# A change to a kernel

A Trainium2 kernel in Tile for eight cores. Each change is traced through the code before it is run; then its result is given, and at the end why.

## The inputs

From the reference program:

~~~python
kernel_name = 'mk_adaln_d1_jaxref_r8_f9d887'
~~~

The reference program's inputs, by name, type and shape, before any split over the cores:

~~~text
L0_attn_x: bfloat16 [4, 1024, 256]
L0_attn_Wq: bfloat16 [256, 256]
L0_attn_Wk: bfloat16 [256, 64]
L0_attn_Wv: bfloat16 [256, 64]
L0_attn_Wout: bfloat16 [256, 256]
L0_ffn_gate_w: bfloat16 [64, 256]
L0_ffn_gate_bias: bfloat16 [64]
L0_ffn_w1: bfloat16 [64, 64, 256]
L0_ffn_w2: bfloat16 [64, 256, 64]
L0_ffn_shared_up: bfloat16 [256, 256]
L0_ffn_shared_down: bfloat16 [256, 256]
L0_c: bfloat16 [4, 256]
L0_wmod: bfloat16 [256, 1536]
~~~

## The kernel

This version passes the check below.

~~~python
import numpy as np
from contextlib import ExitStack
import concourse.bass as bass
import concourse.tile as tile
from concourse import mybir
from ml_dtypes import bfloat16 as npbf16
BF = mybir.dt.bfloat16
F32 = mybir.dt.float32
ACT = mybir.ActivationFunctionType
ALU = mybir.AluOpType
def input_shard_spec():
    return {
        "L0_attn_x": (("core_a", "core_b"), None, None),
        "L0_c": (("core_a", "core_b"), None),
    }
def _consts():
    ident = np.eye(128, dtype=np.float32)
    rot = np.zeros((128, 128), np.float32)
    sel = np.zeros((128, 128), np.float32)
    e16 = np.zeros((128, 128), np.float32)
    for kh in range(4):
        o = 32 * kh
        for d in range(8):
            rot[o + d + 8, o + d] = -1.0
            rot[o + d, o + d + 8] = 1.0
        sel[o + 16, kh] = 1.0
        e16[0, o + 16] = 1.0
    frac = np.arange(0, 16, 2, dtype=np.float32) / np.float32(16)
    ts = np.float32(10000.0) ** frac
    ang = np.arange(1024, dtype=np.float32)[:, None] * (np.float32(1.0) / ts)[None, :]
    cs = np.zeros((128, 2, 1024), np.float32)
    for kh in range(4):
        for d in range(16):
            cs[32 * kh + d, 0] = np.cos(ang[:, d % 8])
            cs[32 * kh + d, 1] = np.sin(ang[:, d % 8])
        cs[32 * kh + 16, 0] = 1.0
    cs2 = np.stack([cs, np.concatenate([cs[:, :, 512:], cs[:, :, :512]], axis=2)], axis=0)
    aug = np.arange(128) % 32 == 16
    onesk = np.ones((128, 128), np.float32)
    onesk[aug, :] = 0.0
    onesk[:, aug] = 0.0
    pack = np.concatenate([ident, rot, sel, e16, onesk], axis=1).astype(npbf16)
    epsc = np.zeros((128, 7), np.float32)
    epsc[:, 0] = 1e-5
    epsc[:, 1] = 1e-6
    epsc[:, 2] = np.where(aug, 1.0, 1e-6)
    epsc[:, 3] = np.where((np.arange(128) // 32) % 2 == 0, 0.0, -30000.0)
    epsc[:, 4] = np.where((np.arange(128) // 32) % 2 == 1, 0.0, -30000.0)
    epsc[:, 5] = (np.arange(128) // 32) % 2 == 0
    epsc[:, 6] = (np.arange(128) // 32) % 2 == 1
    ex = np.zeros((64, 32, 2, 64), np.float32)
    for e in range(64):
        ex[e, e % 32, e // 32, :] = 1.0
    return ident, pack, cs2.reshape(2 * 128, 2048).astype(npbf16), epsc, ex.reshape(64, 4096).astype(npbf16)
def kernel(tc, ins, outs):
    nc = tc.nc
    P = 128
    x, c_in = ins["L0_attn_x"], ins["L0_c"]
    out = outs[0]
    ident_np, pack_np, cs_np, eps_np, ex_np = _consts()
    ident32_d = nc.inline_tensor(ident_np, name="ident32")
    pack_d = nc.inline_tensor(pack_np, name="packc")
    cs_d = nc.inline_tensor(cs_np, name="cossin")
    eps_d = nc.inline_tensor(eps_np, name="epsc")
    ex_d = nc.inline_tensor(ex_np, name="expand")
    E = mybir.EngineType
    nc.scalar.preload_act_table_set("natural_log_exp_and_others")
    pid = nc.sync.partition_id()
    half = pid % 2
    with ExitStack() as es:
        cp = es.enter_context(tc.tile_pool(name="const", bufs=1))
        wk = es.enter_context(tc.tile_pool(name="work", bufs=2))
        pp = es.enter_context(tc.tile_pool(name="probs", bufs=4))
        dr = es.enter_context(tc.tile_pool(name="dram", bufs=2, space=bass.MemoryType.DRAM))
        psS = es.enter_context(tc.psum_pool(name="psS", bufs=2))
        psA = es.enter_context(tc.psum_pool(name="psA", bufs=1))
        psH = es.enter_context(tc.psum_pool(name="psH", bufs=1))
        psY = es.enter_context(tc.psum_pool(name="psY", bufs=1))
        psM = es.enter_context(tc.psum_pool(name="psM", bufs=1))
        bank = {"a": psA, "h": psH, "y": psY, "m": psM}
        def ps(tag, shape, dt, name):
            return bank[tag].tile(shape, dt, name=name, tag=tag)
        es.enter_context(tc.manual_schedule(engines={E.PE, E.Activation, E.DVE, E.Pool, E.SP}))
        mm = nc.tensor.matmul
        cT = cp.tile([P, 2], BF, name="cT")
        with nc.allow_non_contiguous_dma(reason="tiny"):
            nc.scalar.dma_start(out=cT[:], in_=c_in[0, :].rearrange("(k p) -> p k", p=P))
        wmod = cp.tile([P, 2, 1536], BF, name="wmod")
        wmv = ins["L0_wmod"].rearrange("(k p) m -> p k m", p=P)
        nc.scalar.dma_start(out=wmod[:, :, 0:512], in_=wmv[:, :, 0:512])
        eps = cp.tile([P, 7], F32, name="eps")
        nc.scalar.dma_start(out=eps[:], in_=eps_d[:, :])
        xt = cp.tile([P, 8, 256], BF, name="xt")
        nc.sync.dma_start(out=xt[:, 0:4, :], in_=x[0, bass.ds(half * 512, 512), :].rearrange("(t p) c -> p t c", p=P))
        nc.sync.dma_start(out=xt[:, 4:8, :], in_=x[0, bass.ds((1 - half) * 512, 512), :].rearrange("(t p) c -> p t c", p=P))
        pack = cp.tile([P, 640], BF, name="pack")
        nc.sync.dma_start(out=pack[:], in_=pack_d[:, :])
        ident, rot, sel, e16, onesk = (pack[:, 128 * i : 128 * i + 128] for i in range(5))
        wkv = cp.tile([P, 2, 2, 64], BF, name="wkv")
        nc.sync.dma_start(out=wkv[:, :, 0, :], in_=ins["L0_attn_Wk"].rearrange("(k p) m -> p k m", p=P))
        wqn = cp.tile([P, 2, 256], BF, name="wqn")
        nc.sync.dma_start(out=wqn[:], in_=ins["L0_attn_Wq"].rearrange("(k p) m -> p k m", p=P))
        cs = cp.tile([P, 2, 1024], BF, name="cs")
        nc.sync.dma_start(out=cs[:].rearrange("p a b -> p (a b)"), in_=cs_d[bass.ds(half * 128, 128), :])
        nc.sync.dma_start(out=wkv[:, :, 1, :], in_=ins["L0_attn_Wv"].rearrange("(k p) m -> p k m", p=P))
        nc.sync.dma_start(out=wmod[:, :, 512:1536], in_=wmv[:, :, 512:1536])
        wo = cp.tile([P, 4, 256], BF, name="wo")
        wo_v = ins["L0_attn_Wout"].rearrange("(kh g d) c -> kh d g c", kh=4, g=4)
        ones = cp.tile([P, 512], BF, name="ones")
        nc.vector.memset(ones[:], 1.0)
        wt_ = psS.tile([P, 2, 512], F32, name="warmup", tag="s")
        def warm(n, w=None):
            for _ in range(n):
                mm(wt_[:, 0, :] if w is None else w, lhsT=ones[:, 0:128], rhs=ones[:], start=True, stop=True)
        wkp = cp.tile([P, 2, 2, 4, 32], BF, name="wkp")
        nc.vector.memset(wkp[:], 0.0)
        wq = cp.tile([P, 2, 2, 4, 4, 32], BF, name="wq")
        nc.vector.memset(wq[:], 0.0)
        nc.vector.memset(wo[:], 0.0)
        va = cp.tile([P, 8, 4, 32], BF, name="va")
        nc.gpsimd.memset(va[:], 1.0)
        for kh in range(4):
            nc.sync.dma_start(out=wo[32 * kh : 32 * kh + 16, :, :], in_=wo_v[kh])
        w2n = [wk.tile([P, 32, 128], BF, name=f"w2n{i}", tag="sqb") for i in range(2)]
        w2v = ins["L0_ffn_w2"].rearrange("e (p t) i -> p e (t i)", t=2)
        for q in range(4):
            nc.sync.dma_start(out=w2n[q // 2][:, 16 * (q % 2) : 16 * (q % 2) + 16, :], in_=w2v[:, 16 * q : 16 * q + 16, :])
        ident32 = cp.tile([P, 128], F32, name="ident32")
        nc.sync.dma_start(out=ident32[:], in_=ident32_d[:, :])
        bias = cp.tile([P, 64], BF, name="bias")
        nc.sync.dma_start(out=bias[:], in_=ins["L0_ffn_gate_bias"][:].partition_broadcast(P))
        w1T = cp.tile([P, 2, 34 * 128], BF, name="w1T")
        w2T = cp.tile([P, 34, 2, 128], BF, name="w2T")
        gwT = cp.tile([P, 2, 64], BF, name="gwT")
        sdT = cp.tile([P, 2, 256], BF, name="sdT")
        nc.sync.dma_start_transpose(out=gwT[:], in_=ins["L0_ffn_gate_w"][:, :])
        w1f = ins["L0_ffn_w1"].rearrange("e i h -> (e i) h")
        for q in range(4):
            nc.sync.dma_start_transpose(out=w1T[:, :, q * 1024 : (q + 1) * 1024], in_=w1f[q * 1024 : (q + 1) * 1024, :])
        nc.sync.dma_start_transpose(out=w1T[:, :, 4096:4352], in_=ins["L0_ffn_shared_up"][:, :])
        nc.sync.dma_start_transpose(out=sdT[:], in_=ins["L0_ffn_shared_down"][:, :])
        ex = cp.tile([64, 32, 128], BF, name="ex")
        nc.sync.dma_start(out=ex[:].rearrange("p a b -> p (a b)"), in_=ex_d[:, :])
        wkv_k = wkv[:, :, 0, :].rearrange("p k (h d) -> p k h d", h=4)
        nc.gpsimd.tensor_copy(wkp[:, :, 0, :, 0:16], wkv_k)
        nc.gpsimd.tensor_copy(wkp[:, :, 1, :, 8:16], wkv_k[:, :, :, 0:8])
        nc.gpsimd.tensor_scalar(wkp[:, :, 1, :, 0:8], wkv_k[:, :, :, 8:16], -1.0, None, op0=ALU.mult)
        sce = cp.tile([P, 2], F32, name="sce")
        nc.scalar.activation(sce[:], cT[:], ACT.Exp, scale=-1.0)
        wqv = [wqn[:, k, :].rearrange("p (h g d) -> p g h d", h=4, g=4) for k in range(2)]
        for k in range(2):
            nc.scalar.copy(wq[:, k, 0, :, :, 0:16], wqv[k])
            nc.gpsimd.tensor_copy(wq[:, k, 1, :, :, 8:16], wqv[k][:, :, :, 0:8])
            nc.gpsimd.tensor_scalar(wq[:, k, 1, :, :, 0:8], wqv[k][:, :, :, 8:16], -1.0, None, op0=ALU.mult)
        sc = cp.tile([P, 2], BF, name="sc")
        modc = cp.tile([P, 8], F32, name="modc")
        gg = cp.tile([P, 2, 256], F32, name="gg")
        wog = cp.tile([P, 4, 256], BF, name="wog")
        def modcols(lo, cols, tag):
            mps = ps(tag, [P, 4], F32, "mps")
            for j, cb_ in enumerate(cols):
                for k in range(2):
                    mm(mps[:, j : j + 1], lhsT=wmod[:, k, cb_ * 128 : cb_ * 128 + 128], rhs=sc[:, k : k + 1], start=(k == 0), stop=(k == 1))
            return lambda: (
                nc.vector.tensor_copy(modc[:, lo : lo + 2], mps[:, 0:2]),
                nc.vector.tensor_scalar(modc[:, lo + 2 : lo + 4], mps[:, 2:4], 1.0, None, op0=ALU.add),
            )
        st = cp.tile([P, 8, 6], F32, name="st")
        mv = cp.tile([P, 8, 2], F32, name="mv")
        rs = cp.tile([P, 8], F32, name="rs")
        xn = wk.tile([P, 8, 256], BF, name="xn", tag="w2r", bufs=3)
        hT = cp.tile([P, 2, 1024], BF, name="hT")
        kTh = [cp.tile([P, 1024], BF, name=f"kT{i}") for i in range(2)]
        def k_fin(i, t1, ri, lo):
            nc.vector.tensor_tensor(kTh[i][:, lo : lo + 512], t1[:, 0, :], ri[:], op=ALU.mult)
        qT = cp.tile([P, 4, 4, 128], BF, name="qT")
        def bn(t):
            nc.vector.bn_stats(st[:, t, :], xt[:, t, :])
        def ag(t):
            nc.vector.bn_aggr(mv[:, t, :], st[:, t, :])
        def rstd(hf):
            s_ = slice(hf * 4, hf * 4 + 4)
            nc.scalar.activation(rs[:, s_], mv[:, s_, 1], ACT.Ln, bias=eps[:, 0:1])
            nc.scalar.activation(rs[:, s_], rs[:, s_], ACT.Exp, scale=-0.5)
        def xnorm(u, eng):
            eng.tensor_scalar(xn[:, u, :], xt[:, u, :], mv[:, u, 0:1], rs[:, u : u + 1], op0=ALU.subtract, op1=ALU.mult)
        def transposes(hf, k, tag):
            tp = ps(tag, [P, 512], BF, "tp")
            for t in range(4):
                nc.tensor.transpose(tp[:, t * 128 : t * 128 + 128], xn[:, hf * 4 + t, k * 128 : k * 128 + 128], ident)
            return tp
        def hT_dve(hf, k, tp):
            nc.vector.tensor_scalar(hT[:, k, hf * 512 : hf * 512 + 512], tp[:], modc[:, 2 + k : 3 + k], modc[:, k : k + 1], op0=ALU.mult, op1=ALU.add)
        def hT_act(hf, k, tp):
            nc.scalar.activation(hT[:, k, hf * 512 : hf * 512 + 512], tp[:], ACT.Identity, scale=modc[:, 2 + k : 3 + k], bias=modc[:, k : k + 1])
        def kproj(hf, rt, dst):
            if rt == 0:
                mm(dst, lhsT=e16, rhs=ones[:], start=True, stop=False)
            for k in range(2):
                mm(dst, lhsT=wkp[:, k, rt, :, :].rearrange("p h d -> p (h d)"), rhs=hT[:, k, hf * 512 : hf * 512 + 512], start=(k == 0 and rt == 1), stop=(k == 1))
        def vproj(hf, tag):
            vp = ps(tag, [P, 4, 64], F32, "vp")
            for t in range(4):
                for k in range(2):
                    mm(vp[:, t, :], lhsT=hT[:, k, hf * 512 + t * 128 : hf * 512 + t * 128 + 128], rhs=wkv[:, k, 1, :], start=(k == 0), stop=(k == 1))
            return vp
        def v_evac(hf, vp):
            nc.vector.tensor_copy(va[:, hf * 4 : hf * 4 + 4, :, 0:16], vp[:].rearrange("p t (h d) -> p t h d", h=4))
        def rope_mults(nm, plain, rotd, n, w, tok0, pool_t2):
            t1 = wk.tile([P, n, w], BF, name="t1" + nm, tag="t1")
            t2 = wk.tile([P, n, w], BF, name="t2" + nm, tag="t2")
            csb = [cs[:, i, tok0 : tok0 + w].unsqueeze(1).broadcast_to([P, n, w]) for i in range(2)]
            (nc.gpsimd if pool_t2 else nc.vector).tensor_tensor(t2[:], rotd.rearrange("p (n w) -> p n w", n=n), csb[1], op=ALU.mult)
            nc.vector.tensor_tensor(t1[:], plain.rearrange("p (n w) -> p n w", n=n), csb[0], op=ALU.mult)
            return t1, t2
        def rope_sum(t1, t2, eng=None):
            (eng or nc.vector).tensor_tensor(t1[:], t1[:], t2[:], op=ALU.add)
        def sumsq(sq, n, tag, w):
            ss = ps(tag, [P, w], F32, "ss")
            for g in range(n):
                mm(ss[:], lhsT=onesk, rhs=sq[:, g * w : g * w + w], start=(g == 0), stop=(g == n - 1))
            return ss
        def rinv_ln(ss, w, dim):
            ri = wk.tile([P, w], F32, name="ri", tag=f"ri{w}")
            nc.scalar.activation(ri[:], ss[:], ACT.Ln, scale=1.0 / dim, bias=eps[:, 2:3])
            return ri
        def rinv_exp(ri, w, off=None):
            rib = wk.tile([P, w], BF, name="rib", tag=f"rib{w}")
            nc.scalar.activation(rib[:], ri[:], ACT.Exp, scale=-0.5, bias=0.0 if off is None else eps[:, 3 + off : 4 + off])
            return rib
        s_tiles, p_tiles, av_tiles = {}, {}, {}
        def S(n):
            if n >= 64:
                return
            c, kb, hp = n // 16, (n % 16) // 2, n % 2
            s = psS.tile([P, 2, 512], F32, name="s", tag="s")
            for h2 in range(2):
                o = 64 * h2
                mm(s[:, h2, :], lhsT=kTh[hp][o : o + 64, kb * 128 : kb * 128 + 128], rhs=qT[o : o + 64, c, :, :].rearrange("p g t -> p (g t)"), start=True, stop=True)
            s_tiles[n] = s
        def EXP(n):
            hp = n % 2
            if hp == 0:
                p_tiles[n // 2] = pp.tile([P, 4, 512], BF, name="pt", tag="pt")
            pt = p_tiles[n // 2]
            nc.scalar.activation(pt[:, 2 * hp : 2 * hp + 2, :], s_tiles.pop(n)[:], ACT.Exp, scale=0.25)
        def AV(kk):
            c, kb = kk // 8, kk % 8
            if kb == 0:
                av_tiles[c] = ps("a", [P, 512], F32, "av")
            av, pt = av_tiles[c], p_tiles.pop(kk)
            for kh in range(4):
                mm(av[32 * kh : 32 * kh + 32, :], lhsT=va[:, kb, kh, :], rhs=pt[:, 2 * (kh % 2) + kh // 2, :], start=(kb == 0), stop=(kb == 7), tile_position=(0, 32 * kh))
        x1s, x2bs, st_ = {}, {}, {}
        def c_avs(c):
            avs = wk.tile([P, 4, 128], BF, name="avs", tag="avs")
            nc.vector.tensor_copy(avs[:].rearrange("p g t -> p (g t)"), av_tiles.pop(c)[:])
            st_["avs"] = avs
        def c_dn(c):
            avs = st_["avs"]
            dn = ps("m", [P, 4, 4], F32, "dn")
            for g in range(4):
                mm(dn[:, g, :], lhsT=avs[:, g, :], rhs=sel[:, 0:4], start=True, stop=True)
            rec = wk.tile([P, 4, 4], F32, name="rec", tag="rec")
            nc.vector.reciprocal(rec[:], dn[:])
            recb = wk.tile([P, 4, 4, 32], BF, name="recb", tag="recb")
            nc.vector.tensor_copy(recb[:], rec[:].unsqueeze(3).broadcast_to([P, 4, 4, 32]))
            st_["recb"] = recb
        def c_db(c):
            avs, recb = st_["avs"], st_["recb"]
            db = ps("m", [P, 4, 128], F32, "db")
            for g in range(4):
                mm(db[:, g, :], lhsT=recb[:, g, :, :].rearrange("p a b -> p (a b)"), rhs=ident, start=True, stop=True)
            enc = wk.tile([P, 4, 128], BF, name="enc", tag="enc")
            nc.vector.tensor_tensor(enc[:], avs[:], db[:], op=ALU.mult)
            st_["enc"] = enc
        def c_ap(c):
            enc = st_["enc"]
            ap = ps("m", [P, 256], F32, "ap")
            for g in range(4):
                mm(ap[:], lhsT=enc[:, g, :], rhs=wog[:, g, :], start=(g == 0), stop=(g == 3))
            x1 = wk.tile([P, 256], F32, name="x1", tag="x1", bufs=3)
            nc.vector.tensor_tensor(x1[:], ap[:], xt[:, c, :], op=ALU.add)
            x1s[c] = x1
            st2 = wk.tile([P, 6], F32, name="st2", tag="st2")
            mv2 = wk.tile([P, 2], F32, name="mv2", tag="mv2")
            nc.vector.bn_stats(st2[:], x1[:])
            nc.vector.bn_aggr(mv2[:], st2[:])
            st_["mv2"] = mv2
        def c_rs(c):
            r2s = wk.tile([P, 1], F32, name="r2s", tag="r2s")
            nc.scalar.activation(r2s[:], st_["mv2"][:, 1:2], ACT.Ln, bias=eps[:, 0:1])
            nc.scalar.activation(r2s[:], r2s[:], ACT.Exp, scale=-0.5)
            st_["r2s"] = r2s
        def c_x2(c):
            x2 = wk.tile([P, 256], F32, name="x2", tag="x2", bufs=1)
            nc.vector.tensor_scalar(x2[:], x1s[c][:], st_["mv2"][:, 0:1], st_["r2s"][:], op0=ALU.subtract, op1=ALU.mult)
            st_["x2"] = x2
        def c_tp2(c):
            x2 = st_["x2"]
            tp = ps("m", [P, 2, 128], F32, "tp2")
            for k in range(2):
                nc.tensor.transpose(tp[:, k, :], x2[:, k * 128 : k * 128 + 128], ident32[:])
            x2f = wk.tile([P, 2, 128], F32, name="x2f", tag="x2f", bufs=1)
            x2b = wk.tile([P, 2, 128], BF, name="x2b", tag="x2b")
            for k in range(2):
                if c == 3 and k == 1:
                    nc.scalar.activation(x2f[:, k, :], tp[:, k, :], ACT.Identity, scale=modc[:, 6 + k : 7 + k], bias=modc[:, 4 + k : 5 + k])
                else:
                    nc.vector.tensor_scalar(x2f[:, k, :], tp[:, k, :], modc[:, 6 + k : 7 + k], modc[:, 4 + k : 5 + k], op0=ALU.mult, op1=ALU.add)
            nc.vector.tensor_copy(x2b[:], x2f[:])
            x2bs[c] = x2b
            st_["x2f"] = x2f
        gw32 = cp.tile([P, 2, 64], F32, name="gw32")
        def c_lg(c):
            x2f = st_["x2f"]
            lg = ps("m", [P, 64], F32, "lg")
            for k in range(2):
                mm(lg[:], lhsT=x2f[:, k, :], rhs=gw32[:, k, :], start=(k == 0), stop=(k == 1))
            st_["lg"] = lg
        def c_sg(c):
            scr = wk.tile([P, 64], F32, name="scr", tag="scr")
            nc.scalar.activation(scr[:], st_["lg"][:], ACT.Exp, scale=-1.0)
            st_["scr"] = scr
        def c_r1(c):
            scr = st_["scr"]
            nc.vector.tensor_scalar(scr[:], scr[:], 1.0, None, op0=ALU.add)
            nc.vector.reciprocal(scr[:], scr[:])
            sb = wk.tile([P, 64], F32, name="sb", tag="sb")
            nc.vector.tensor_tensor(sb[:], scr[:], bias[:], op=ALU.add)
            st_["sb"] = sb
        def c_r2(c):
            sb = st_["sb"]
            t8 = wk.tile([P, 8, 8], F32, name="t8", tag="t8")
            for g in range(8):
                nc.vector.max(t8[:, g, :], sb[:, g * 8 : g * 8 + 8])
            gs = wk.tile([P, 8], F32, name="gs", tag="gs")
            nc.vector.tensor_tensor(gs[:], t8[:, :, 0], t8[:, :, 1], op=ALU.add)
            gm = wk.tile([P, 8], F32, name="gm", tag="gm")
            nc.vector.max(gm[:], gs[:])
            msk = wk.tile([P, 8], F32, name="msk", tag="msk")
            nc.vector.tensor_scalar(msk[:], gs[:], gm[:, 3:4], -1e30, op0=ALU.is_lt, op1=ALU.mult)
            st_["msk"] = msk
        def c_r3(c):
            sb, msk, scr = st_["sb"], st_["msk"], st_["scr"]
            mk = wk.tile([P, 64], F32, name="mk", tag="mk")
            nc.vector.tensor_tensor(mk[:].rearrange("p (g e) -> p g e", g=8), sb[:].rearrange("p (g e) -> p g e", g=8), msk[:].unsqueeze(2).broadcast_to([P, 8, 8]), op=ALU.add)
            m8 = wk.tile([P, 8], F32, name="m8", tag="m8")
            nc.vector.max(m8[:], mk[:])
            wd = wk.tile([P, 2, 32], BF, name="wd", tag="wd")
            sm = wk.tile([P, 1], F32, name="sm", tag="sm", bufs=3)
            nc.vector.scalar_tensor_tensor(wd[:].rearrange("p t i -> p i t"), mk[:].rearrange("p (i t) -> p i t", t=2), m8[:, 5:6], scr[:].rearrange("p (i t) -> p i t", t=2), op0=ALU.is_ge, op1=ALU.mult, accum_out=sm[:])
            st_["wd"] = wd
            sms[c] = sm
        sms = {}
        def c_sm(c):
            sm = sms[c]
            nc.vector.tensor_scalar(sm[:], sm[:], 1e-20, 0.4, op0=ALU.add, op1=ALU.mult)
            nc.vector.reciprocal(sm[:], sm[:])
        wbs = {}
        def c_wt(c):
            wtp = ps("m", [64, 128], BF, "wtp")
            nc.tensor.transpose(wtp[:], st_["wd"][:].rearrange("p t i -> p (t i)"), ident)
            wts = wk.tile([64, 128], BF, name="wts", tag="wts")
            nc.vector.tensor_copy(wts[:], wtp[:])
            st_["wts"] = wts
            if c < 3:
                wdr = dr.tile([64, 128], BF, name="wdr", tag="wdr")
                nc.sync.dma_start(out=wdr[:], in_=wts[:])
                wb = wk.tile([P, 32, 128], BF, name="wb", tag="sqb")
                for q in range(2):
                    for t in range(2):
                        nc.sync.dma_start(
                            out=wb[64 * t : 64 * t + 64, 16 * q : 16 * q + 16, :].rearrange("p i k -> p (i k)"),
                            in_=wdr[32 * t + 16 * q : 32 * t + 16 * q + 16, :].rearrange("i k -> (i k)").partition_broadcast(64),
                        )
                wbs[c] = wb
        sqs, ys = {}, {}
        GR = [8, 0, 1, 2, 3, 4, 5, 6, 7]
        def mm1(c, h, j, blk):
            for k in range(2):
                mm(h[:, j, :], lhsT=w1T[:, k, blk * 128 : blk * 128 + 128], rhs=x2bs[c][:, k, :], start=(k == 0), stop=(k == 1))
        def e_up(c, i, act=False):
            b4 = GR[i]
            nb = 4 if b4 < 8 else 2
            h = ps("h" if i % 2 == 1 or (i == 8 and c < 2) else "m", [P, 4, 128], F32, "h")
            for j in range(nb):
                mm1(c, h, j, b4 * 4 + j)
            u = wk.tile([P, 4, 128], BF, name="u", tag="u", bufs=5)
            if act:
                nc.scalar.activation(u[:, 0:nb, :], h[:, 0:nb, :], ACT.Relu)
            else:
                nc.vector.tensor_scalar(u[:, 0:nb, :], h[:, 0:nb, :], 0.0, None, op0=ALU.max)
            sq = wk.tile([P, 4, 128], BF, name="sq", tag="sq", bufs=14)
            if act and i % 2 == 1:
                nc.scalar.activation(sq[:, 0:nb, :], u[:, 0:nb, :], ACT.Square)
            else:
                (nc.vector if i % 2 == 1 else nc.gpsimd).tensor_tensor(sq[:, 0:nb, :], u[:, 0:nb, :], u[:, 0:nb, :], op=ALU.mult)
            sqs[c, i] = sq
        def e_w(c, i, eng=None):
            b4 = GR[i]
            if b4 < 8:
                sq = sqs[c, i]
                (eng or nc.vector).tensor_tensor(sq[:], sq[:], wbs[c][:, b4 * 4 : b4 * 4 + 4, :], op=ALU.mult)
        def e_mm2(y, r2, j, blk, first, last):
            mm(y, lhsT=r2[:, j, :], rhs=w2T[:, blk, :, :].rearrange("p t h -> p (t h)"), start=first, stop=last)
        gg1 = gg[:, 1, :].rearrange("p (h t) -> p h t", t=2)
        def e_down(c, i):
            b4 = GR[i]
            if i == 0:
                ys[c] = ps("y", [P, 2, 256], F32, "y")
                for j in range(2):
                    e_mm2(ys[c][:, 1, :], sqs[c, i], j, b4 * 4 + j, j == 0, j == 1)
            else:
                for j in range(4):
                    e_mm2(ys[c][:, 0, :], sqs[c, i], j, b4 * 4 + j, i == 1 and j == 0, i == 8 and j == 3)
        def e_base(c):
            t = wk.tile([P, 256], F32, name="yb", tag="yb")
            nc.vector.tensor_tensor(t[:].rearrange("p (h t) -> p h t", t=2), ys[c][:, 1, :].rearrange("p (t h) -> p h t", t=2), gg1, op=ALU.mult)
            (nc.vector if c == 3 else nc.gpsimd).tensor_tensor(t[:], t[:], x1s[c][:], op=ALU.add)
            ys[c, "b"] = t
        oall = cp.tile([P, 4, 256], BF, name="oall")
        every = [cp.tile([P, 8, 256], BF, name=f"every{c}") for c in range(4)]
        hold = {}
        def open_cc():
            hold["cc"] = es.enter_context(tc.collective(replica_groups=[list(range(8))], shared_outs=[e[:] for e in every], sems=4))
        def e_out(c):
            cc = hold["cc"]
            yo = wk.tile([P, 256], F32, name="yo", tag="yo", bufs=1)
            nc.vector.scalar_tensor_tensor(yo[:].rearrange("p (h t) -> p h t", t=2), ys[c][:, 0, :].rearrange("p (t h) -> p h t", t=2), sms[c][:], gg1, op0=ALU.mult, op1=ALU.mult)
            nc.vector.tensor_tensor(oall[:, c, :], yo[:], ys[c, "b"][:], op=ALU.add)
            hold[c] = cc.remote_dma_broadcast_einops(every[c][:], oall[:, c, :], remote_sem=cc.sems[c], repeat="R p f -> S p R f")
        def e_store(c):
            cc = hold["cc"]
            cc.wait_inc(cc.sems[c], hold[c], acquire=[every[c][:]])
            for b in range(2):
                (nc.sync if b == 0 or c < 3 else nc.scalar).dma_start(
                    out=out[2 * b : 2 * b + 2].rearrange("b (r t p) c -> t p (b r) c", p=P, r=2)[c],
                    in_=every[c][:, 4 * b : 4 * b + 4, :],
                )
        w2e = [w[:].rearrange("p (b e) (t i) -> p b t e i", e=2, t=2) for w in w2n]
        def w2_arrange(b4):
            w2r = wk.tile([P, 8, 2, 2, 64], BF, name="w2r", tag="w2r", bufs=3)
            o = 8 * b4 % 16
            for t in range(2):
                nc.gpsimd.tensor_copy(w2r[:, :, t, :, :], w2e[b4 // 2][:, o : o + 8, t, :, :])
            st_["w2r", b4] = w2r
        def w2_step(b4, tag):
            tp = ps(tag, [P, 4, 2, 128], BF, "tpw")
            for bb in range(4):
                for t in range(2):
                    mm(tp[:, bb, t, :], lhsT=st_["w2r", b4 // 2][:, (b4 % 2) * 4 + bb, t, :, :].rearrange("p e i -> p (e i)"), rhs=ident, start=True, stop=True, is_transpose=True)
            nc.vector.tensor_copy(w2T[:, b4 * 4 : b4 * 4 + 4, :, :], tp[:])
        def q_proj(c):
            qp = ps("h", [P, 4, 128], F32, "qp")
            for g in range(4):
                for k in range(2):
                    mm(qp[:, g, :], lhsT=wq[:, k, 0, g, :, :].rearrange("p h d -> p (h d)"), rhs=hT[:, k, c * 128 : c * 128 + 128], start=(k == 0), stop=(k == 1))
            raw = wk.tile([P, 512], BF, name="raw", tag="raw")
            nc.vector.tensor_copy(raw[:], qp[:].rearrange("p g t -> p (g t)"))
            sq = wk.tile([P, 512], BF, name="sqq", tag="sqq")
            nc.vector.tensor_tensor(sq[:], raw[:], raw[:], op=ALU.mult)
            st_["q"] = raw, sq
        def q_ss(c):
            st_["qss"] = sumsq(st_["q"][1], 4, "h", 128)
        def q_ri(c):
            st_["qri"] = rinv_exp(rinv_ln(st_["qss"], 128, 256), 128)
        def q_cs(c):
            raw = st_["q"][0][:].rearrange("p (g t) -> p g t", g=4)
            csr = wk.tile([P, 2, 128], BF, name="csr", tag="csr")
            nc.vector.tensor_tensor(csr[:], cs[:, :, c * 128 : c * 128 + 128], st_["qri"][:].unsqueeze(1).broadcast_to([P, 2, 128]), op=ALU.mult)
            a = wk.tile([P, 4, 128], BF, name="qa", tag="t1")
            b = wk.tile([P, 4, 128], BF, name="qb", tag="t2")
            nc.vector.tensor_tensor(b[:], raw, csr[:, 1:2, :].broadcast_to([P, 4, 128]), op=ALU.mult)
            nc.vector.tensor_tensor(a[:], raw, csr[:, 0:1, :].broadcast_to([P, 4, 128]), op=ALU.mult)
            st_["qab"] = a, b
        def q_rot(c):
            a, b = st_["qab"]
            r = ps("h", [P, 512], F32, "rq")
            mm(r[:], lhsT=rot, rhs=b[:].rearrange("p g t -> p (g t)"), start=True, stop=True)
            nc.vector.tensor_tensor(qT[:, c, :, :].rearrange("p g t -> p (g t)"), a[:].rearrange("p g t -> p (g t)"), r[:], op=ALU.add)
        for t in range(4):
            bn(t)
        nc.vector.tensor_scalar(sce[:], sce[:], 1.0, None, op0=ALU.add)
        for t in range(4):
            ag(t)
        nc.vector.reciprocal(sce[:], sce[:])
        nc.vector.tensor_tensor(sc[:], sce[:], cT[:], op=ALU.mult)
        rstd(0)
        warm(13)
        mod0 = modcols(0, [0, 1, 2, 3], "a")
        warm(4)
        bn(4)
        mod0()
        for u in range(4):
            xnorm(u, nc.vector)
        tp0 = transposes(0, 0, "h")
        tp1 = transposes(0, 1, "m")
        bn(5)
        hT_dve(0, 0, tp0)
        hT_act(0, 1, tp1)
        for t in (6, 7):
            bn(t)
        for t in range(4, 8):
            ag(t)
        rstd(1)
        warm(4)
        kp0 = psS.tile([P, 2, 512], F32, name="kp0", tag="s")
        kproj(0, 0, kp0[:, 0, :])
        sqk = wk.tile([P, 512], BF, name="sqk", tag="sqq")
        nc.scalar.activation(sqk[:], kp0[:, 0, :], ACT.Square)
        kr0 = ps("y", [P, 512], F32, "kr0")
        kproj(0, 1, kr0[:])
        qp0 = psS.tile([P, 2, 512], F32, name="qp0", tag="s")
        qr0 = ps("a", [P, 512], F32, "qr0")
        def qproj0(rt, dst):
            for g in range(4):
                for k in range(2):
                    mm(dst[:, g * 128 : g * 128 + 128], lhsT=wq[:, k, rt, g, :, :].rearrange("p h d -> p (h d)"), rhs=hT[:, k, 0:128], start=(k == 0), stop=(k == 1))
        qproj0(0, qp0[:, 0, :])
        ssk = sumsq(sqk, 1, "h", 512)
        sqq = wk.tile([P, 512], BF, name="sqq0", tag="sqq")
        nc.scalar.activation(sqq[:], qp0[:, 0, :], ACT.Square)
        k1, k2 = rope_mults("k", kp0[:, 0, :], kr0[:], 1, 512, 0, False)
        lnk = rinv_ln(ssk, 512, 64)
        qproj0(1, qr0[:])
        ssq = sumsq(sqq, 4, "m", 128)
        rope_sum(k1, k2, nc.gpsimd)
        rika = rinv_exp(lnk, 512, 0)
        lnq = rinv_ln(ssq, 128, 256)
        riq = rinv_exp(lnq, 128)
        rikb = rinv_exp(lnk, 512, 1)
        q1, q2 = rope_mults("q", qp0[:, 0, :], qr0[:], 4, 128, 0, False)
        rope_sum(q1, q2)
        k_fin(0, k1, rika, 0)
        nc.vector.tensor_tensor(qT[:, 0, :, :], q1[:], riq[:].unsqueeze(1).broadcast_to([P, 4, 128]), op=ALU.mult)
        k_fin(1, k1, rikb, 0)
        for u in range(4, 8):
            xnorm(u, nc.vector)
        vp0 = vproj(0, "h")
        w2_ = ps("m", [P, 512], F32, "warm2")
        warm(5, w2_[:])
        S(0)
        S(1)
        tp2 = transposes(1, 0, "m")
        tp3 = transposes(1, 1, "y")
        v_evac(0, vp0)
        hT_dve(1, 0, tp2)
        hT_dve(1, 1, tp3)
        fill = {}
        post = {}
        def at(n, *fs):
            fill.setdefault(n, []).extend(fs)
        def late(n, *fs):
            post.setdefault(n, []).extend(fs)
        K1 = {}
        def k1_plain():
            K1["p"] = ps("h", [P, 512], F32, "kp1")
            kproj(1, 0, K1["p"][:])
            K1["sq"] = wk.tile([P, 512], BF, name="sqk1", tag="sqq")
        def k1_rot():
            K1["r"] = ps("m", [P, 512], F32, "kr1")
            kproj(1, 1, K1["r"][:])
        def k1_sq():
            nc.scalar.activation(K1["sq"][:], K1["p"][:], ACT.Square)
        def k1_mult():
            K1["t"] = rope_mults("k1", K1["p"][:], K1["r"][:], 1, 512, 512, False)
            rope_sum(*K1["t"], nc.gpsimd)
        def k1_ss():
            K1["ss"] = sumsq(K1["sq"], 1, "y", 512)
        def k1_ri():
            ln = rinv_ln(K1["ss"], 512, 64)
            K1["ri"] = rinv_exp(ln, 512)
        def k1_fin():
            t = K1["t"][0][:, 0, :]
            nc.vector.tensor_tensor(t, t, K1["ri"][:], op=ALU.mult)
            for i in range(2):
                nc.vector.tensor_scalar(kTh[i][:, 512:1024], t, eps[:, 5 + i : 6 + i], None, op0=ALU.mult)
        def v1():
            v_evac(1, vproj(1, "h"))
        at(0, k1_plain)
        at(1, k1_sq, k1_rot, k1_ss, k1_mult)
        at(2, k1_ri)
        at(3, k1_fin, v1)
        G = {}
        def mod1():
            modcols(4, [6, 7, 8, 9], "h")()
            scb = cp.tile([P, 2, 128], BF, name="scb")
            nc.vector.tensor_copy(scb[:], sc[:].unsqueeze(2).broadcast_to([P, 2, 128]))
            G["scb"] = scb
        def mod2():
            gps = ps("h", [P, 512], F32, "gps")
            for j, base in enumerate((512, 1280)):
                for k in range(2):
                    mm(gps[:, j * 256 : j * 256 + 256], lhsT=G["scb"][:, k, :], rhs=wmod[:, k, base : base + 256], start=(k == 0), stop=(k == 1))
            G["gps"] = gps
            gsg = wk.tile([P, 512], F32, name="gsg", tag="ri512")
            nc.vector.tensor_scalar(gsg[:], gps[:], 0.0, 2.0, op0=ALU.is_ge, op1=ALU.mult)
            nc.vector.tensor_scalar(gsg[:], gsg[:], -1.0, None, op0=ALU.add)
            G["gsg"] = gsg
        def mod3():
            gab = gg[:].rearrange("p a b -> p (a b)")
            nc.vector.tensor_tensor(gab, G["gps"][:], G["gsg"][:], op=ALU.mult)
            nc.vector.scalar_tensor_tensor(gab, gab, 0.25, G["gsg"][:], op0=ALU.max, op1=ALU.mult)
        def mod4():
            nc.gpsimd.tensor_tensor(wog[:], wo[:], gg[:, 0:1, :].broadcast_to([P, 4, 256]), op=ALU.mult)
        W = lambda j: (lambda: w2_step(j, "ym"[j % 2]))
        A = lambda j: (lambda: w2_arrange(j))
        at(2, A(0))
        at(4, mod1, A(1))
        at(5, W(0))
        at(6, mod2)
        at(7, W(1), A(2))
        at(8, mod3)
        at(9, W(2))
        late(9, lambda: q_proj(1))
        at(10, mod4, A(3))
        at(11, W(3))
        late(11, lambda: q_ss(1))
        at(13, W(4), lambda: q_ri(1), lambda: q_cs(1))
        late(13, lambda: q_rot(1))
        at(15, W(5))
        at(16, lambda: w2_step(6, "y"))
        at(18, lambda: w2_step(7, "y"))
        at(18, lambda: nc.gpsimd.tensor_copy(gw32[:], gwT[:]))
        at(20, lambda: nc.gpsimd.tensor_copy(w2T[:, 32:34, :, :], sdT[:].rearrange("p b (h t) -> p b t h", t=2)))
        at(21, open_cc)
        for c in range(3):
            B = 16 * (c + 1)
            F = lambda f, c=c: (lambda: f(c))
            late(B - 1, F(c_avs))
            late(B + 0, F(c_dn))
            late(B + 1, F(c_db))
            late(B + 2, F(c_ap))
            at(B + 4, F(c_rs), F(c_x2))
            late(B + 5, F(c_tp2))
            late(B + 6, F(c_lg))
            at(B + 7, F(c_sg))
            at(B + 8, F(c_r1))
            at(B + 9, F(c_r2))
            at(B + 10, F(c_r3))
            late(B + 11, F(c_wt))
            at(B + 13, F(c_sm))
            if c < 2:
                Q = lambda f, c=c: (lambda: f(c + 2))
                late(B + 3, Q(q_proj))
                late(B + 5, Q(q_ss))
                at(B + 7, Q(q_ri), Q(q_cs))
                late(B + 7, Q(q_rot))
            for i in range(9 if c < 2 else 4):
                at(B + 8 + ((5 * i) // 4 if c < 2 else 2 * i), lambda c=c, i=i: e_up(c, i))
            if c < 2:
                for i in range(9):
                    at(B + 18 + (5 * i) // 4, lambda c=c, i=i: e_w(c, i))
                    at(B + 19 + (5 * i) // 4, lambda c=c, i=i: e_down(c, i))
                at(B + 21, F(e_base))
                at(B + 30, F(e_out))
        at(55, lambda: e_store(0))
        for n in range(64):
            EXP(n)
            for f in fill.get(n, []):
                f()
            S(n + 2)
            if n % 4 == 3:
                AV((n - 3) // 2)
                AV((n - 1) // 2)
            for f in post.get(n, []):
                f()
        us = []
        pair = {}
        def wexp(wts, b4, dst):
            for j in range(4):
                mm(dst[:, j, :], lhsT=ex[:, b4 * 4 + j, :], rhs=wts[:], start=True, stop=True)
            return dst
        def up(b8):
            nb = 8 if b8 < 4 else 2
            h = psS.tile([P, 8, 128], F32, name="hs", tag="s")
            for j in range(nb):
                mm1(3, h, j, b8 * 8 + j)
            if len(us) % 2 == 0:
                pair["t"] = wk.tile([P, 2, 8, 128], BF, name="ut", tag="w2r", bufs=3)
            u = pair["t"][:, len(us) % 2, 0:nb, :]
            nc.scalar.activation(u, h[:, 0:nb, :], ACT.Relu)
            us.append(u)
        c_avs(3)
        wa_ = ps("a", [P, 512], F32, "warm3")
        e_up(2, 4, True)
        e_up(2, 5, True)
        c_dn(3)
        e_up(2, 6, True)
        e_up(2, 7, True)
        c_db(3)
        e_up(2, 8, True)
        e_down(2, 0)
        e_w(2, 1)
        e_w(2, 2, nc.gpsimd)
        e_w(2, 3)
        c_ap(3)
        e_w(2, 4)
        e_down(2, 1)
        e_down(2, 2)
        e_down(2, 3)
        c_rs(3)
        e_w(2, 5)
        e_w(2, 6, nc.gpsimd)
        e_down(2, 4)
        c_x2(3)
        e_w(2, 7)
        e_down(2, 5)
        c_tp2(3)
        e_w(2, 8)
        e_down(2, 6)
        warm(2, wa_[:])
        c_lg(3)
        c_sg(3)
        e_store(1)
        up(4)
        nc.gpsimd.tensor_tensor(us[0], us[0], us[0], op=ALU.mult)
        c_r1(3)
        up(0)
        nc.gpsimd.tensor_tensor(us[1], us[1], us[1], op=ALU.mult)
        up(1)
        nc.gpsimd.tensor_tensor(us[2], us[2], us[2], op=ALU.mult)
        e_down(2, 7)
        c_r2(3)
        up(2)
        e_down(2, 8)
        nc.scalar.activation(us[3], us[3], ACT.Square)
        up(3)
        e_base(2)
        c_r3(3)
        c_wt(3)
        wts3 = st_["wts"]
        e_out(2)
        e_store(2)
        pend = {}
        def wnew(b4):
            pend[b4] = wexp(wts3, b4, ps("hma"[b4 % 3], [P, 4, 128], F32, "wbp"))
        def wmul(b4):
            wbp = pend.pop(b4)
            r2 = us[1 + b4 // 2][:, (b4 % 2) * 4 : (b4 % 2) * 4 + 4, :]
            if b4 % 2 == 1:
                wsb = wk.tile([P, 4, 128], BF, name="wsb", tag="wsb")
                nc.scalar.copy(wsb[:], wbp[:])
                wbp = wsb
            nc.vector.tensor_tensor(r2, r2, wbp[:], op=ALU.mult)
        def down(b4):
            r2 = us[1 + b4 // 2][:, (b4 % 2) * 4 : (b4 % 2) * 4 + 4, :]
            for j in range(4):
                e_mm2(yt[:, 0, :], r2, j, b4 * 4 + j, b4 == 0 and j == 0, b4 == 7 and j == 3)
        yt = ps("y", [P, 2, 256], F32, "y")
        ys[3] = yt
        wnew(0)
        wnew(1)
        for j in range(2):
            e_mm2(yt[:, 1, :], us[0], j, 32 + j, j == 0, j == 1)
        nc.scalar.activation(us[4][:, 0:4, :], us[4][:, 0:4, :], ACT.Square)
        wmul(0)
        nc.vector.tensor_tensor(us[4][:, 4:8, :], us[4][:, 4:8, :], us[4][:, 4:8, :], op=ALU.mult)
        wnew(2)
        wmul(1)
        c_sm(3)
        for b4 in range(8):
            if b4 + 3 < 8:
                wnew(b4 + 3)
            down(b4)
            if b4 + 2 < 8:
                wmul(b4 + 2)
            if b4 == 1:
                e_base(3)
        e_out(3)
        e_store(3)
~~~

## The check

Each version is built for the chip and then run in the instruction-level simulator with its race detector on. The run must end, and the outputs must be finite and agree with the reference within bounds. A version can fail by a data race, a semaphore race, a deadlock, NaN or inf, wrong values, a read of memory that it has not written, or a refusal by the build. The simulator fills memory that was never written with NaN and refuses most reads of bytes that still belong to an earlier tile. Tile gives a tile its slot at its first write; tiles of one tag take their slots in the order in which the code first writes them, while other ready work may be reordered; a deadlock over slots is found when the kernel is built.

## Change 1, to the kernel above

~~~diff
--- before.py
+++ after.py
@@ -121,24 +121,24 @@
         nc.gpsimd.memset(va[:], 1.0)
         for kh in range(4):
             nc.sync.dma_start(out=wo[32 * kh : 32 * kh + 16, :, :], in_=wo_v[kh])
-        w2n = [wk.tile([P, 32, 128], BF, name=f"w2n{i}", tag="sqb") for i in range(2)]
-        w2v = ins["L0_ffn_w2"].rearrange("e (p t) i -> p e (t i)", t=2)
+        w2d = [dr.tile([256, 1024], BF, name=f"w2d{q}", tag=f"w2d{q}", bufs=1) for q in range(4)]
         for q in range(4):
-            nc.sync.dma_start(out=w2n[q // 2][:, 16 * (q % 2) : 16 * (q % 2) + 16, :], in_=w2v[:, 16 * q : 16 * q + 16, :])
+            nc.sync.dma_start(out=w2d[q][:, :].rearrange("h (e i) -> h e i", e=16), in_=ins["L0_ffn_w2"][16 * q : 16 * q + 16].rearrange("e h i -> h e i"))
         ident32 = cp.tile([P, 128], F32, name="ident32")
         nc.sync.dma_start(out=ident32[:], in_=ident32_d[:, :])
         bias = cp.tile([P, 64], BF, name="bias")
         nc.sync.dma_start(out=bias[:], in_=ins["L0_ffn_gate_bias"][:].partition_broadcast(P))
         w1T = cp.tile([P, 2, 34 * 128], BF, name="w1T")
-        w2T = cp.tile([P, 34, 2, 128], BF, name="w2T")
+        w2T = cp.tile([P, 34, 256], BF, name="w2T")
         gwT = cp.tile([P, 2, 64], BF, name="gwT")
-        sdT = cp.tile([P, 2, 256], BF, name="sdT")
         nc.sync.dma_start_transpose(out=gwT[:], in_=ins["L0_ffn_gate_w"][:, :])
         w1f = ins["L0_ffn_w1"].rearrange("e i h -> (e i) h")
         for q in range(4):
             nc.sync.dma_start_transpose(out=w1T[:, :, q * 1024 : (q + 1) * 1024], in_=w1f[q * 1024 : (q + 1) * 1024, :])
         nc.sync.dma_start_transpose(out=w1T[:, :, 4096:4352], in_=ins["L0_ffn_shared_up"][:, :])
-        nc.sync.dma_start_transpose(out=sdT[:], in_=ins["L0_ffn_shared_down"][:, :])
+        nc.sync.dma_start_transpose(out=w2T[:, 32:34, :], in_=ins["L0_ffn_shared_down"][:, :])
+        for q in range(4):
+            nc.sync.dma_start_transpose(out=w2T[:, 8 * q : 8 * q + 8, :], in_=w2d[q][:, :])
         ex = cp.tile([64, 32, 128], BF, name="ex")
         nc.sync.dma_start(out=ex[:].rearrange("p a b -> p (a b)"), in_=ex_d[:, :])
         wkv_k = wkv[:, :, 0, :].rearrange("p k (h d) -> p k h d", h=4)
@@ -403,8 +403,8 @@
                 sq = sqs[c, i]
                 (eng or nc.vector).tensor_tensor(sq[:], sq[:], wbs[c][:, b4 * 4 : b4 * 4 + 4, :], op=ALU.mult)
         def e_mm2(y, r2, j, blk, first, last):
-            mm(y, lhsT=r2[:, j, :], rhs=w2T[:, blk, :, :].rearrange("p t h -> p (t h)"), start=first, stop=last)
-        gg1 = gg[:, 1, :].rearrange("p (h t) -> p h t", t=2)
+            mm(y, lhsT=r2[:, j, :], rhs=w2T[:, blk, :], start=first, stop=last)
+        gg1 = gg[:, 1, :]
         def e_down(c, i):
             b4 = GR[i]
             if i == 0:
@@ -416,7 +416,7 @@
                     e_mm2(ys[c][:, 0, :], sqs[c, i], j, b4 * 4 + j, i == 1 and j == 0, i == 8 and j == 3)
         def e_base(c):
             t = wk.tile([P, 256], F32, name="yb", tag="yb")
-            nc.vector.tensor_tensor(t[:].rearrange("p (h t) -> p h t", t=2), ys[c][:, 1, :].rearrange("p (t h) -> p h t", t=2), gg1, op=ALU.mult)
+            nc.vector.tensor_tensor(t[:], ys[c][:, 1, :], gg1, op=ALU.mult)
             (nc.vector if c == 3 else nc.gpsimd).tensor_tensor(t[:], t[:], x1s[c][:], op=ALU.add)
             ys[c, "b"] = t
         oall = cp.tile([P, 4, 256], BF, name="oall")
@@ -427,7 +427,7 @@
         def e_out(c):
             cc = hold["cc"]
             yo = wk.tile([P, 256], F32, name="yo", tag="yo", bufs=1)
-            nc.vector.scalar_tensor_tensor(yo[:].rearrange("p (h t) -> p h t", t=2), ys[c][:, 0, :].rearrange("p (t h) -> p h t", t=2), sms[c][:], gg1, op0=ALU.mult, op1=ALU.mult)
+            nc.vector.scalar_tensor_tensor(yo[:], ys[c][:, 0, :], sms[c][:], gg1, op0=ALU.mult, op1=ALU.mult)
             nc.vector.tensor_tensor(oall[:, c, :], yo[:], ys[c, "b"][:], op=ALU.add)
             hold[c] = cc.remote_dma_broadcast_einops(every[c][:], oall[:, c, :], remote_sem=cc.sems[c], repeat="R p f -> S p R f")
         def e_store(c):
@@ -438,19 +438,6 @@
                     out=out[2 * b : 2 * b + 2].rearrange("b (r t p) c -> t p (b r) c", p=P, r=2)[c],
                     in_=every[c][:, 4 * b : 4 * b + 4, :],
                 )
-        w2e = [w[:].rearrange("p (b e) (t i) -> p b t e i", e=2, t=2) for w in w2n]
-        def w2_arrange(b4):
-            w2r = wk.tile([P, 8, 2, 2, 64], BF, name="w2r", tag="w2r", bufs=3)
-            o = 8 * b4 % 16
-            for t in range(2):
-                nc.gpsimd.tensor_copy(w2r[:, :, t, :, :], w2e[b4 // 2][:, o : o + 8, t, :, :])
-            st_["w2r", b4] = w2r
-        def w2_step(b4, tag):
-            tp = ps(tag, [P, 4, 2, 128], BF, "tpw")
-            for bb in range(4):
-                for t in range(2):
-                    mm(tp[:, bb, t, :], lhsT=st_["w2r", b4 // 2][:, (b4 % 2) * 4 + bb, t, :, :].rearrange("p e i -> p (e i)"), rhs=ident, start=True, stop=True, is_transpose=True)
-            nc.vector.tensor_copy(w2T[:, b4 * 4 : b4 * 4 + 4, :, :], tp[:])
         def q_proj(c):
             qp = ps("h", [P, 4, 128], F32, "qp")
             for g in range(4):
@@ -584,12 +571,12 @@
         at(3, k1_fin, v1)
         G = {}
         def mod1():
-            modcols(4, [6, 7, 8, 9], "h")()
+            modcols(4, [6, 7, 8, 9], "m")()
             scb = cp.tile([P, 2, 128], BF, name="scb")
             nc.vector.tensor_copy(scb[:], sc[:].unsqueeze(2).broadcast_to([P, 2, 128]))
             G["scb"] = scb
         def mod2():
-            gps = ps("h", [P, 512], F32, "gps")
+            gps = ps("m", [P, 512], F32, "gps")
             for j, base in enumerate((512, 1280)):
                 for k in range(2):
                     mm(gps[:, j * 256 : j * 256 + 256], lhsT=G["scb"][:, k, :], rhs=wmod[:, k, base : base + 256], start=(k == 0), stop=(k == 1))
@@ -604,26 +591,15 @@
             nc.vector.scalar_tensor_tensor(gab, gab, 0.25, G["gsg"][:], op0=ALU.max, op1=ALU.mult)
         def mod4():
             nc.gpsimd.tensor_tensor(wog[:], wo[:], gg[:, 0:1, :].broadcast_to([P, 4, 256]), op=ALU.mult)
-        W = lambda j: (lambda: w2_step(j, "ym"[j % 2]))
-        A = lambda j: (lambda: w2_arrange(j))
-        at(2, A(0))
-        at(4, mod1, A(1))
-        at(5, W(0))
+        at(4, mod1)
         at(6, mod2)
-        at(7, W(1), A(2))
         at(8, mod3)
-        at(9, W(2))
-        late(9, lambda: q_proj(1))
-        at(10, mod4, A(3))
-        at(11, W(3))
-        late(11, lambda: q_ss(1))
-        at(13, W(4), lambda: q_ri(1), lambda: q_cs(1))
-        late(13, lambda: q_rot(1))
-        at(15, W(5))
-        at(16, lambda: w2_step(6, "y"))
-        at(18, lambda: w2_step(7, "y"))
+        late(7, lambda: q_proj(1))
+        at(10, mod4)
+        late(9, lambda: q_ss(1))
+        at(11, lambda: q_ri(1), lambda: q_cs(1))
+        late(12, lambda: q_rot(1))
         at(18, lambda: nc.gpsimd.tensor_copy(gw32[:], gwT[:]))
-        at(20, lambda: nc.gpsimd.tensor_copy(w2T[:, 32:34, :, :], sdT[:].rearrange("p b (h t) -> p b t h", t=2)))
         at(21, open_cc)
         for c in range(3):
             B = 16 * (c + 1)
@@ -646,7 +622,7 @@
                 late(B + 3, Q(q_proj))
                 late(B + 5, Q(q_ss))
                 at(B + 7, Q(q_ri), Q(q_cs))
-                late(B + 7, Q(q_rot))
+                late(B + 8, Q(q_rot))
             for i in range(9 if c < 2 else 4):
                 at(B + 8 + ((5 * i) // 4 if c < 2 else 2 * i), lambda c=c, i=i: e_up(c, i))
             if c < 2:
~~~

### Trace

1. The diff, hunk by hunk.
 - Loads: SBUF tiles `w2n` (tag `sqb`) go. Four DRAM tiles `w2d{q}` [256, 1024] BF arrive, one tag each, `bufs=1`, each filled by a DRAM-to-DRAM DMA on SP.
 - `w2T` changes from [P, 34, 2, 128] to [P, 34, 256]. `sdT` goes. Five DMA transposes write `w2T` directly.
 - `e_mm2`, `gg1`, `e_base`, `e_out`: the split column order (t h) becomes natural order.
 - `w2e`, `w2_arrange`, `w2_step` go, and with them uses of tag `w2r` and PSUM tags `y` and `m`.
 - `mod1` and `mod2` move from PSUM tag `h` to `m`.
 - Schedule: all `A`, `W` entries and the `sdT` copy go. q_proj(1) moves to late 7, q_ss(1) to late 9, q_ri/q_cs(1) to 11, q_rot(1) to late 12.
 - q_rot(c+2) moves from late B+7 to late B+8.

2. Shapes of the `w2d` fill. The old view `"e (p t) i -> p e (t i)"` with t=2, 128 partitions and a row of 128 gives w2 as e=64, h=256, i=64. The source slice `[16 * q : 16 * q + 16]` rearranged to `h e i` is [256, 16, 64]. The destination [256, 1024] split with `e=16` is [256, 16, 64]. Shapes and dtype agree, so no cast is requested on the SP queue. The innermost run is 64 elements, contiguous on both sides. Runs of 128 B are slow, not wrong. At most 256*16 = 4096 runs are split over the engines, far below the 65,535 per-engine limit that the Trainium skill states under DMA descriptors. Every destination element is named once. Closed.

3. Does the transpose give the right orientation? The unchanged `w1T[:, :, q*1024:...]` takes `w1f` rows [1024, 256] into [P, 2, 1024], and `mm1` uses `w1T[:, k, blk*128...]` as lhsT with contraction over h = k*128+p. So out[p, k, r] = in[r, k*128+p]. For the new call, in_ is [256, 1024] and out is [P, 8, 256], hence out[p, b, h] = w2d[q][h, b*128+p].
 - q=0, b=0: p=0..63 is expert 0, p=64..127 is expert 1, i = p%64.
 - q=1, b=3: w2T block 11, columns 384..511 of w2d[1], experts 16+6 and 16+7 = 22, 23.
 - q=3, b=7: block 31, columns 896..1023, experts 62 and 63.
 The up projection's block blk holds `(e i)` rows blk*128.., experts 2*blk and 2*blk+1. Block 11 is experts 22 and 23. The contraction index agrees for every block.

4. Shared expert. `w2T[:, 32:34, :]` takes `shared_down` [256, 256] into [P, 2, 256], the very shape the old `sdT` had. Block 32+b holds shared-up units b*128+p. `e_down` with i=0 uses GR[0]=8, so blocks 32 and 33. Block and row agree. `up(4)` also uses blocks 32, 33, and the tail uses `32 + j`. Closed.

5. Legality of the transposes. The destination is SBUF, the dtype is two bytes, and the issuing engine is SP, which is HWDGE. The partition count is 128 and rows are multiples of 16. Block starts are 8q*512 B = 4096q B, and 32*512 = 16384 B, both multiples of 32 relative to the tile. The source has 1024 columns, eight blocks of 128, where earlier calls had two; the Trainium skill gives no cap on the block count. The remaining difference is the source being a DRAM pool tile; `wdr` already serves as a DMA source in the same way.

6. Question: can a transpose read `w2d[q]` before its fill lands? Both go through SP, and the Trainium skill warns that two DMAs on one queue are not ordered and that the completion semaphore must be waited on. `w2d[q]` is a tracked pool tile written by `dma_start(out=w2d[q][:, :]...)` and read by `in_=w2d[q][:, :]`. Tile records this read-after-write and generates the wait. `manual_schedule` fixes issue order; the same path already carries `wdr` written then read in `c_wt`. The wait sits on SP after the fills were issued on SP, so it depends only on earlier work. No cycle.

7. Crossbar exclusivity. All transposes are issued from SP, thus one descriptor stream. The remote broadcast starts at B+30 = 46 at the earliest, and Tile serializes transposes against remote sends. The transposes depend on nothing later than loads, so that wait ends.

8. Who writes `w2T` before its first read? The first reader is `e_down(0, 0)` at 16+19 = 35, blocks 32 and 33, written by the shared transpose. i=1 (GR 0) reads blocks 0..3, written by q=0. The last, i=8 (GR 7), reads blocks 28..31, written by q=3. All 34 blocks are covered: 0..31 by four slices of 8, plus two. DMA completion is waited on by PE.

9. Column order. `e_mm2` rhs is [P, 256], output `ys[c][:, 0, :]` is [P, 256] in natural h. Previously (t h) was unscrambled with h = 2p+t. Now `gg[:, 1, :]`, `x1s[c]`, `yo` and `oall` are all natural. `e_base` reads one PSUM input on the vector engine; `scalar_tensor_tensor` in `e_out` likewise. The gpsimd add in `e_base` reads only SBUF. A leftover `(t h)` view would give wrong values, but the printed users `e_base` and `e_out` are both converted, and the tail uses the same functions.

10. PSUM tag `m`, one slot. Order now: `tp2`, `kr1` at 1 (last read in `k1_mult` at 1), `mps` at 4 (read by the returned copies at once), `gps` at 6 (last read in `mod3` at 8), then `dn` at late 16. No other `m` write lies between 6 and 8 because W(1) went. No crossing.
 In `gps`, group j=0 closes with k=1 before j=1 starts, so the bank-wide clear does not hit an open group.

11. PSUM tag `h`. `kp1` at 0, last read in `k1_mult` at 1. `vp` at 3, read in v_evac. `qp` late 7, read by the `raw` copy. `ss` late 9, read by the Ln at 11. `rq` late 12, read at once. For c+2: `qp` late B+3, `ss` late B+5, Ln at B+7, `rq` late B+8. `e_up` at B+8 is i=0, tag `m`; i=1 is at B+8+1 = B+9, tag `h`. So `rq` is written and read before the odd one. At B+8 the `m` tile `h` follows `lg`, whose read is `c_sg` at B+7. No tile is needed after its successor is issued.

12. Deadlines. qT chunk 1 is first read by S(16), issued at n=14; q_rot(1) is at late 12. Chunk 2: late 24, S(32) at n=30. Chunk 3: late 40, S(48) at n=46. q_proj(1) at late 7 reads hT columns 128..255, written with half 0 before the loop. `csr` is made at 11 before `q_rot`. Closed.

13. Work tags. `w2r` now holds `xn` and three `ut` tiles (5 `up` calls, pairs), bufs=3, 4096 B each as before; `xn` is dead by then. `sqb` holds only `wb`, three tiles in two slots; the third is written at c=2 after e_w(0) ends. `y` runs kr0, tp3, k1 ss, ys[0]. SBUF shrinks by `sdT`, 1024 B per partition.

14. Dangling names: `w2n`, `w2e`, `sdT`, `A`, `W` and `st_["w2r", ...]` have no remaining printed reader.

15. Weighing: no fault follows from the traced lines. The riskiest new access is the transposed read of `w2d[q]`, closed by the tracked tile between `out=w2d[q][:, :]` and `in_=w2d[q][:, :]`. The remaining doubt is a builder limit on a [256, 1024] transpose from a DRAM tile. The forecast is that the run ends with matching outputs.

Verdict before the run: it passes the check (chance of passing: 86 in 100).

### Result

The version passed the check.

## Why change 1 passed

A near version deadlocked:

~~~text
concourse.bass_interp.DeadlockException: Deadlock detected!
Tile qp_491 (needed by I-492, InstMatmult from kernel.py::445) is waiting for a slot of tag 'h' of pool 'psH' (bufs=1); all of that tag's slots are held by gps_468.
If the tiles on a line above must be live at the same time, raise bufs= for their tag or give some of them another tag.
Core 0, ins I-493, InstMatmult from kernel.py::445 deadlocked waiting for instruction I-492, InstMatmult from kernel.py::445 to start in instruction I-493
Core 0, ins I-494, InstMatmult from kernel.py::445 deadlocked waiting for instruction I-493, InstMatmult from kernel.py::445 to start in instruction I-494
[cut]
~~~

From that version to this one:

~~~diff
--- before.py
+++ after.py
@@ -572,10 +572,10 @@
         G = {}
         def mod1():
-            modcols(4, [6, 7, 8, 9], "h")()
+            modcols(4, [6, 7, 8, 9], "m")()
             scb = cp.tile([P, 2, 128], BF, name="scb")
             nc.vector.tensor_copy(scb[:], sc[:].unsqueeze(2).broadcast_to([P, 2, 128]))
             G["scb"] = scb
         def mod2():
-            gps = ps("h", [P, 512], F32, "gps")
+            gps = ps("m", [P, 512], F32, "gps")
             for j, base in enumerate((512, 1280)):
                 for k in range(2):
~~~

The fragile place is the one-slot PSUM tags `h` and `m` once q_proj(1) moves to `late(7, lambda: q_proj(1))`. `gps` is written in `mod2` at 6 and last read in `mod3` at 8, by `G["gps"][:], G["gsg"][:]`. So it is live across the point where `qp` wants a bank of tag `h`.

The line that keeps it right is `gps = ps("m", [P, 512], F32, "gps")`. Tag `m` has no other first write between 6 and 8, and `qp` finds `h` free, since the `vp` of `v1` was read at 3.

In the near version `gps` is on `"h"`. The message says the slot needed by `qp_491` is held by `gps_468`. The tag has one slot, so the `qp` matmuls wait for a release that needs `mod3`'s read. That read is written after q_proj(1), whose own vector instructions (`raw`, `sqq`) come first on DVE and wait for `qp`; this is likely the cycle, since the printed part of the message stops at PE. Before the change q_proj(1) stood at late 9, after `mod3` at 8, and that order protected the shared tag.

The loads hold too: Tile orders each `w2d[q]` fill before its transpose.

The trace in hindsight. The forecast was right. Step 10 decided it with step 11: `gps` lies on `m` from 6 to 8 with no other `m` write between, while `qp` takes `h` at late 7. The near run shows that the same `qp` deadlocks when `gps` holds `h`.

Step 13's order "`y` runs kr0, tp3, k1 ss, ys[0]" matches the code, and its `sqb` count of three `wb` in two slots stands as well.

Step 5 left open a builder limit on a [256, 1024] transpose from a DRAM tile; the pass settles that for the build and simulator, not for the chip. Step 6 rested on Tile tracking DRAM tiles, and the pass agrees.

To carry over. When a step that first writes a one-slot PSUM tag is moved earlier in a manual schedule, check that every earlier tile of that tag has its last read written before the new place, as with `gps` and `qp`.
